# Second half of the adjacency transposed by DMA (GpSimd cast, SBUF-to-SBUF transpose on the sync queue), with adjT re-laid by row chunk and the output buffer folded into xs

A Trainium2 kernel in raw Bass, reviewed for correctness before it was run.

## The reference

~~~python
import numpy as np
import jax
import jax.numpy as jnp
def _softmax(x, axis=-1):
    return jax.nn.softmax(x, axis=axis)
def _gelu(x):
    return jax.nn.gelu(x, approximate=True)
def _silu(x):
    return jax.nn.silu(x)
def _sigmoid(x):
    return jax.nn.sigmoid(x)
def _layernorm(x, axis=-1, eps=1e-05):
    m = jnp.mean(x, axis=axis, keepdims=True)
    v = jnp.var(x, axis=axis, keepdims=True)
    return (x - m) / jnp.sqrt(v + eps)
def _scatter_add(tgt, idx, src, axis=0):
    return tgt.at[idx].add(src)
def _segment_sum(src, seg, n):
    return jax.ops.segment_sum(src, seg, n)
kernel_name = 'mk_adj_resnorm_d2_adj_r2_de5e19'
def setup_inputs(seed: int=0):
    np.random.seed(seed)
    _w = jnp.asarray
    def _rec_inputs():
        import jax
        import jax.numpy as jnp
        _gk = jax.random.key(seed)
        x = -9.806e-05 + 1 * jax.random.normal(jax.random.fold_in(_gk, 1), (2048, 64), jnp.float32)
        _a = jax.random.bernoulli(jax.random.fold_in(_gk, 2), 0.000976562, (2048, 2048))
        _af = _a.astype(jnp.float32)
        adj = _af
        return (x, adj)
    x, adj = _rec_inputs()
    def _L0_gnn_setup():
        import jax, jax.numpy as jnp
        import numpy as np
        N, D_IN, D_OUT = (4096, 64, 64)
        MAX_NEIGH = 100
        DECAY = 0.5
        key = jax.random.key(seed)
        k1, k2, k3, k4 = jax.random.split(key, 4)
        stdv = 1.0 / np.sqrt(D_OUT)
        inputs = {'input': jax.random.normal(k1, (N, D_IN), dtype=jnp.float32), 'adj': jax.random.randint(k2, (N, N), 0, 2).astype(jnp.float32), 'weight': jax.random.uniform(k3, (D_IN, D_OUT), minval=-stdv, maxval=stdv, dtype=jnp.float32), 'bias': jax.random.uniform(k4, (D_OUT,), minval=-stdv, maxval=stdv, dtype=jnp.float32)}
        return inputs
    _L0_gnn_all = _L0_gnn_setup()
    _L0_gnn_in = {k: v for k, v in _L0_gnn_all.items() if k in ('weight', 'bias')}
    del _L0_gnn_all
    def _L1_gnn_setup():
        import jax, jax.numpy as jnp
        import numpy as np
        N, D_IN, D_OUT = (8192, 64, 64)
        AVG_DEG = 32.0
        L2_EPS = 1e-12
        key = jax.random.key(seed)
        kx, ka, kw, kb = jax.random.split(key, 4)
        X = jax.random.normal(kx, (N, D_IN), dtype=jnp.float32)
        adj = (jax.random.uniform(ka, (N, N)) < AVG_DEG / N).astype(jnp.float32)
        bound = 1.0 / np.sqrt(2 * D_IN)
        W = jax.random.uniform(kw, (2 * D_IN, D_OUT), dtype=jnp.float32, minval=-bound, maxval=bound)
        b = jax.random.uniform(kb, (D_OUT,), dtype=jnp.float32, minval=-bound, maxval=bound)
        return {'X': X, 'adj': adj, 'W': W, 'b': b}
    _L1_gnn_all = _L1_gnn_setup()
    _L1_gnn_in = {k: v for k, v in _L1_gnn_all.items() if k in ('W', 'b')}
    del _L1_gnn_all
    return {'x': x, 'adj': adj, 'L0_gnn_weight': _L0_gnn_in['weight'], 'L0_gnn_bias': _L0_gnn_in['bias'], 'L1_gnn_W': _L1_gnn_in['W'], 'L1_gnn_b': _L1_gnn_in['b']}
def reference(x, adj, L0_gnn_weight, L0_gnn_bias, L1_gnn_W, L1_gnn_b):
    import jax
    import jax.numpy as jnp
    def _L0_gnn_ref(input, adj, weight, bias):
        import jax, jax.numpy as jnp
        import numpy as np
        N, D_IN, D_OUT = (4096, 64, 64)
        MAX_NEIGH = 100
        DECAY = 0.5
        support = input @ weight
        mask = (adj != 0).astype(support.dtype)
        rank = jnp.cumsum(mask, axis=1)
        deg = rank[:, -1:]
        k = jnp.minimum(deg, float(MAX_NEIGH))
        pos = rank - (deg - k)
        w = mask * jnp.where(pos > 0, DECAY ** (k - pos), 0.0)
        out = w @ support + bias
        return out
    def _L1_gnn_ref(X, adj, W, b):
        import jax, jax.numpy as jnp
        import numpy as np
        N, D_IN, D_OUT = (8192, 64, 64)
        AVG_DEG = 32.0
        L2_EPS = 1e-12
        deg = jnp.clip(jnp.sum(adj, axis=1, keepdims=True) + 1.0, 1.0, None)
        h_neigh = (adj @ X + X) / deg
        concat = jnp.concatenate([X, h_neigh], axis=1)
        z = concat @ W + b
        out = jax.nn.relu(z)
        norm = jnp.linalg.norm(out, axis=1, keepdims=True)
        return out / jnp.maximum(norm, L2_EPS)
    x = _layernorm(x + _L0_gnn_ref(x, adj, L0_gnn_weight, L0_gnn_bias), axis=-1)
    x = _layernorm(x + _L1_gnn_ref(x, adj, L1_gnn_W, L1_gnn_b), axis=-1)
    return x
_drawn_inputs = setup_inputs
def setup_inputs(seed=0):
    import zlib
    import numpy as np
    out = dict(_drawn_inputs(seed))
    spreads = {}
    factors = {'L1_gnn_b': 3.942}
    for name, (base, spread) in spreads.items():
        noise = np.random.default_rng([zlib.crc32(name.encode()), seed]).standard_normal(out[name].shape)
        drawn = base * np.exp(spread * noise) if base else spread * noise
        out[name] = jnp.asarray(drawn.astype(out[name].dtype))
    for name, factor in factors.items():
        out[name] = (out[name] * factor).astype(out[name].dtype)
    return out
~~~

## The kernel before

This version passed the check below.

~~~python
from contextlib import ExitStack
import concourse.bass as bass
from concourse import mybir
P = 128
N, D = 2048, 64
NB = N // P
PARTS = 3
PD = PARTS * D
CH = 512
RT = CH // P
PAIRS = N // (2 * CH)
QB = 4
UNITS = 2 * NB // QB
RING = 8
WRING = 4
LAG = 3
PT = 2 * RT
SECOND = NB
FINISH = SECOND + LAG + 1
TS = 256
NEIGH = 100
EXP1 = 128
LN_EPS = 1e-5
SS_MIN = 1e-24
SUP_SCALE = 2.0 ** (127 - NEIGH)
LAYER1 = [(0, 0), (0, 1), (1, 0), (0, 2), (0, 3), (1, 1), (0, 4), (1, 2), (0, 5), (1, 3), (1, 4), (1, 5)]
LAST = 1
ALU = mybir.AluOpType
ACT = mybir.ActivationFunctionType
AX_X = mybir.AxisListType.X
F32 = mybir.dt.float32
BF16 = mybir.dt.bfloat16
I16 = mybir.dt.int16
def build(nc, x, adj, w0, b0, w1, b1, out):
    with ExitStack() as ctx:
        def sb(name, shape, dt):
            return ctx.enter_context(nc.sbuf_tensor(name, shape, dt))
        def psum(name, shape, dt):
            return ctx.enter_context(nc.psum_tensor(name, shape, dt))
        def sem(name):
            return ctx.enter_context(nc.semaphore(name))
        stage = sb("stage", [P, RING, RT, QB * P], F32)
        adjT = sb("adjT", [P, NB, N], BF16)
        wts = sb("wts", [P, 2, WRING, CH], BF16)
        xs = sb("xs", [P, NB, D], F32)
        xb = sb("xb", [P, NB, D], F32)
        xT = sb("xT", [P, NB // 2, P], F32)
        sup32 = sb("sup32", [P, NB, D], F32)
        left32 = sb("left32", [P, NB, D], F32)
        sup = sb("sup", [P, NB, PD], BF16)
        x1 = sb("x1", [P, NB, D], F32)
        x1T = sb("x1T", [P, PT // 2, P], F32)
        yu = sb("yu", [P, NB, 2, D], F32)
        ysp = sb("ysp", [P, NB, PD + 2], BF16)
        suffix = sb("suffix", [P, P], BF16)
        rest = sb("rest", [P, P], BF16)
        ident16 = sb("ident16", [P, P], BF16)
        ident32 = sb("ident32", [P, P], F32)
        wd0 = sb("wd0", [P, 2, D], F32)
        wd1 = sb("wd1", [P, 2, 2, D], F32)
        b0row = sb("b0row", [P, D], F32)
        b1row = sb("b1row", [P, D], F32)
        t0 = sb("t0", [P, 2 * PT, D], F32)
        t1 = sb("t1", [P, 2 * PT, D], F32)
        t2 = sb("t2", [P, 2 * PT, D], F32)
        var = sb("var", [P, 2, 2 * PT], F32)
        root = sb("root", [P, 2, 2 * PT], F32)
        small = sb("small", [P, 4, 2 * PT], F32)
        outs = sb("outs", [P, NB, D], F32)
        acc = psum("acc", [P, PT, TS], F32)
        tmp = psum("tmp", [P, 2, CH], F32)
        cnt = psum("cnt", [P, 2, CH], F32)
        agg = [cnt[:, :, :].rearrange("p b (h n) -> p (b h) n", h=2), acc[:, 0:RT, :], acc[:, RT:PT, :],
               tmp[:, :, :].rearrange("p b (h n) -> p (b h) n", h=2)]
        x_loaded = [sem(f"x_loaded{h}") for h in range(2)]
        w0_loaded = sem("w0_loaded")
        par_loaded = sem("par_loaded")
        adj_loaded = [sem(f"adj_loaded{i}") for i in range(RING)]
        wd_zeroed = sem("wd_zeroed")
        zeroed = sem("zeroed")
        ident32_ready = sem("ident32_ready")
        consts = sem("consts")
        xT_done = sem("xT_done")
        xT_ready = sem("xT_ready")
        sup_done = sem("sup_done")
        sup_steps = sem("sup_steps")
        sup_left = sem("sup_left")
        biased = sem("biased")
        scaled = sem("scaled")
        added = sem("added")
        squared = sem("squared")
        normed = sem("normed")
        summed = sem("summed")
        centred = sem("centred")
        spreads = sem("spreads")
        sup_ready = sem("sup_ready")
        tmp_full = sem("tmp_full")
        tmp_read = sem("tmp_read")
        cnt_done = [sem(f"cnt_done{i}") for i in range(2)]
        w_ready = [sem(f"w_ready{i}") for i in range(2)]
        w_used = [sem(f"w_used{i}") for i in range(2)]
        acc_read = sem("acc_read")
        x1_ready = sem("x1_ready")
        y_ready = sem("y_ready")
        diag_ready = sem("diag_ready")
        agg_done = sem("agg_done")
        chain = sem("chain")
        to_root = sem("to_root")
        rooted = sem("rooted")
        out_ready = sem("out_ready")
        stored = sem("stored")
        groups = [(p, NB // 2 - 1 - k, c) for p in range(PAIRS) for k in range(NB // 2) for c in range(2)]
        fills = []
        for i, g in enumerate(groups):
            if i == FINISH + 5:
                fills += [("x1T", 0)]
            if i == FINISH + 6:
                fills += [("yu", 0, 0), ("yu", 0, 1)]
            fills.append(("adj", g))
        fills += [("x1T", 1), ("yu", 1, 0), ("yu", 1, 1)]
        number = {f: i for i, f in enumerate(fills)}
        def unit(p, bp, c):
            return p * UNITS + (NB // QB - 1 - bp // 2) * 2 + c
        def nth(p, b):
            return p * NB + NB - 1 - b
        x_v = x.rearrange("(t p) d -> p t d", p=P)
        out_v = out.rearrange("(t p) d -> p t d", p=P)
        adj_v = adj.rearrange("(c r p) (q n) -> c q p r n", r=RT, p=P, n=QB * P)
        block = ctx.enter_context(nc.Block())
        @block.sync
        def _(sp):
            for h in (1, 0):
                sp.dma_start(xs[:, h * PT:(h + 1) * PT, :], x_v[:, h * PT:(h + 1) * PT, :]).then_inc(x_loaded[h], 16)
            for p in range(PAIRS):
                for q in range(NB // QB):
                    for c in range(2):
                        u = p * UNITS + 2 * q + c
                        if u >= RING:
                            v = u - RING
                            old = (v // UNITS, 2 * (NB // QB - 1 - v % UNITS // 2), v % 2)
                            sp.wait_ge(tmp_full, number[("adj", old)] + 1)
                        sp.dma_start(stage[:, u % RING, :, :],
                                     adj_v[2 * p + c, NB // QB - 1 - q]).then_inc(adj_loaded[u % RING], 16)
            for g in range(2):
                sp.wait_ge(out_ready, g + 1)
                sp.dma_start(out_v[:, g * PT:(g + 1) * PT, :],
                             outs[:, g * PT:(g + 1) * PT, :]).then_inc(stored, 16)
            sp.wait_ge(stored, 32)
        @block.gpsimd
        def _(pool):
            nc.gpsimd.memset(ident32[:], 0.0).then_inc(zeroed, 1)
            nc.gpsimd.memset(ident16[:], 0.0).then_inc(zeroed, 1)
            nc.gpsimd.memset(suffix[:], -float(EXP1)).then_inc(zeroed, 1)
            nc.gpsimd.memset(rest[:], -float(EXP1)).then_inc(zeroed, 1)
            def select(t, op, fill, s=1):
                return nc.gpsimd.affine_select(out=t[:, :], in_=t[:, :], compare_op=op, fill=fill, base=0,
                                               pattern=[[-s, P]], channel_multiplier=s)
            pool.wait_ge(zeroed, 4)
            select(ident32, ALU.not_equal, 1.0).then_inc(ident32_ready, 1)
            select(ident16, ALU.not_equal, 1.0).then_inc(consts, 1)
            pool.wait_ge(consts, 1)
            select(suffix, ALU.is_ge, 0.0).then_inc(consts, 1)
            select(rest, ALU.is_ge, 0.0, -1).then_inc(consts, 1)
            pool.wait_ge(consts, 3)
            select(suffix, ALU.not_equal, float(EXP1 * NEIGH)).then_inc(consts, 1)
            select(rest, ALU.not_equal, -float(EXP1 * (NEIGH + 1))).then_inc(consts, 1)
            nc.gpsimd.memset(ysp[:, :, PD:PD + 2], 1.0).then_inc(consts, 1)
            for p in range(PAIRS):
                for c in range(2):
                    pool.wait_ge(cnt_done[c], (p + 1) * NB)
                for b in range(p * PT, (p + 1) * PT):
                    d = adjT[:, b, b * P:(b + 1) * P]
                    nc.gpsimd.tensor_tensor(d, d, ident16[:, :], ALU.add).then_inc(diag_ready, 1)
                pool.wait_ge(tmp_read, number[("yu", p, 1)] + 1)
                u = yu[:, p * PT:(p + 1) * PT, 1, :]
                nc.gpsimd.tensor_tensor(u, u, b1row[:, :].unsqueeze(1).to_broadcast([P, PT, D]),
                                        ALU.add).then_inc(biased, 1)
            pool.wait_ge(biased, PAIRS)
            for g, step in LAYER1:
                v = slice(PT * g, PT * g + PT)
                if step == 0:
                    pool.wait_ge(scaled, g + 1)
                    nc.gpsimd.tensor_tensor(t0[:, v, :], t0[:, v, :], yu[:, v, 1, :], ALU.add).then_inc(added, 1)
                if step == 2 and g < LAST:
                    pool.wait_ge(normed, g + 1)
                    nc.gpsimd.tensor_tensor(t0[:, v, :], t0[:, v, :], x1[:, v, :], ALU.add).then_inc(summed, 1)
        @block.scalar
        def _(act):
            act.wait_ge(wd_zeroed, 2)
            for h in range(2):
                act.dma_start(wd0[h * D:(h + 1) * D, h, :], w0).then_inc(w0_loaded, 16)
            act.dma_start(b0row[:, :], b0.partition_broadcast(P)).then_inc(par_loaded, 16)
            act.dma_start(b1row[:, :], b1.partition_broadcast(P)).then_inc(par_loaded, 16)
            for h in range(2):
                act.dma_start(wd1[h * D:(h + 1) * D, h, 0, :], w1[D:2 * D, :]).then_inc(par_loaded, 16)
                act.dma_start(wd1[h * D:(h + 1) * D, h, 1, :], w1[0:D, :]).then_inc(par_loaded, 16)
            for k, h in enumerate((1, 0)):
                act.wait_ge(xT_done, k + 1)
                nc.scalar.copy(xT[:, 4 * h:4 * h + 4, :],
                               acc[:, 2 * h:2 * h + 2, :].rearrange("p a (b n) -> p (a b) n", n=P)).then_inc(xT_ready, 1)
            for k, h in enumerate((1, 0)):
                v = slice(h * PT, (h + 1) * PT)
                act.wait_ge(sup_done, k + 1)
                nc.scalar.activation(sup32[:, v, :], acc[:, 4 + 2 * h:6 + 2 * h, :].rearrange("p a (b d) -> p (a b) d", d=D),
                                     ACT.Copy, scale=SUP_SCALE).then_inc(sup_steps, 1)
                act.wait_ge(sup_steps, 3 * k + 1)
                nc.scalar.copy(sup[:, v, 0:D], sup32[:, v, :]).then_inc(sup_steps, 1)
                act.wait_ge(sup_left, k + 1)
                nc.scalar.copy(sup[:, v, D:2 * D], left32[:, v, :]).then_inc(sup_steps, 1)
            def take_root(n, k, v):
                act.wait_ge(to_root, n + 1)
                nc.scalar.activation(root[:, k, v], var[:, k, v], ACT.Sqrt).then_inc(rooted, 1)
            for p in range(PAIRS):
                for b in reversed(range(NB)):
                    for c in range(2):
                        n = nth(p, b)
                        act.wait_ge(cnt_done[c], n + 1)
                        if n >= WRING:
                            act.wait_ge(w_used[c], n - WRING + 1)
                        nc.scalar.activation(wts[:, c, b % WRING, :].bitcast(I16), cnt[:, c, :],
                                             ACT.Relu).then_inc(w_ready[c], 1)
                    if p == 1 and b == NB - 3 - LAG:
                        take_root(0, 0, slice(0, PT))
            take_root(1, 0, slice(0, PT))
            n = 2
            for g, step in LAYER1:
                v = slice(PT * g, PT * g + PT)
                if step == 0:
                    act.wait_ge(added, g + 1)
                    nc.scalar.activation(t1[:, v, :], t0[:, v, :], ACT.Relu).then_inc(squared, 1)
                    act.wait_ge(squared, 2 * g + 1)
                    nc.scalar.activation(t2[:, v, :], t1[:, v, :], ACT.Square).then_inc(squared, 1)
                if step == 1 or step == 4:
                    take_root(n, 1 if step == 1 else 0, v)
                    n += 1
                if step == 3:
                    act.wait_ge(centred, g + 1)
                    nc.scalar.activation(t1[:, v, :], t2[:, v, :], ACT.Square).then_inc(spreads, 1)
        @block.vector
        def _(dve):
            steps = [0]
            def link(ins):
                steps[0] += 1
                ins.then_inc(chain, 1)
                dve.wait_ge(chain, steps[0])
            roots = [0]
            def tmp_bank(f):
                n = number[f]
                dve.wait_ge(tmp_full, n + 1)
                return tmp[:, n % 2, :]
            def spread(v):
                return v.unsqueeze(2).to_broadcast([P, v.shape[1], D])
            def inverse_root(k, v):
                roots[0] += 1
                dve.wait_ge(rooted, roots[0])
                y, h = small[:, 2, v], small[:, 3, v]
                link(nc.vector.reciprocal(y, root[:, k, v]))
                link(nc.vector.tensor_tensor(h, y, y, ALU.mult))
                link(nc.vector.scalar_tensor_tensor(out=h, in0=h, scalar=-0.5, in1=var[:, k, v],
                                                    op0=ALU.mult, op1=ALU.mult))
                link(nc.vector.scalar_tensor_tensor(out=h, in0=h, scalar=1.5, in1=y, op0=ALU.add, op1=ALU.mult))
                return spread(h)
            def center(v):
                link(nc.vector.reduce_sum(small[:, 0, v], t0[:, v, :], AX_X))
                link(nc.vector.scalar_tensor_tensor(out=t2[:, v, :], in0=spread(small[:, 0, v]), scalar=-1.0 / D,
                                                    in1=t0[:, v, :], op0=ALU.mult, op1=ALU.add))
            def variance(k, v):
                link(nc.vector.tensor_tensor(t1[:, v, :], t2[:, v, :], t2[:, v, :], ALU.mult))
                link(nc.vector.reduce_sum(small[:, 1, v], t1[:, v, :], AX_X))
                nc.vector.tensor_scalar(var[:, k, v], small[:, 1, v], 1.0 / D, LN_EPS,
                                        ALU.mult, ALU.add).then_inc(to_root, 1)
            def finish_layer0(p, step):
                v, w = slice(0, PT), slice(p * PT, (p + 1) * PT)
                if step == 0:
                    for c in range(2):
                        dve.wait_ge(w_used[c], (p + 1) * NB)
                        sums = acc[:, c * RT:(c + 1) * RT, 0:PD].rearrange("p t (k d) -> p t d k", k=PARTS)
                        nc.vector.reduce_sum(t0[:, c * RT:(c + 1) * RT, :], sums, AX_X).then_inc(acc_read, 1)
                if step == 1:
                    dve.wait_ge(acc_read, 2 * p + 2)
                    link(nc.vector.tensor_tensor(t0[:, v, :], t0[:, v, :], xb[:, w, :], ALU.add))
                    center(v)
                if step == 2:
                    variance(0, v)
                if step == 4:
                    r = inverse_root(0, v)
                    nc.vector.tensor_tensor(x1[:, w, :], t2[:, v, :], r, ALU.mult).then_inc(x1_ready, 1)
                if step == 5:
                    bank = tmp_bank(("x1T", p))
                    nc.vector.tensor_copy(x1T[:, :, :], bank.rearrange("p (k n) -> p k n", k=4)).then_inc(tmp_read, 1)
                if step == 6:
                    for h in range(2):
                        bank = tmp_bank(("yu", p, h))
                        t = p * PT + h * RT
                        nc.vector.tensor_copy(yu[:, t:t + RT, :, :],
                                              bank.rearrange("p (t s d) -> p t s d", t=RT, s=2)).then_inc(tmp_read, 1)
                    dve.wait_ge(tmp_read, number[("yu", p, 1)] + 1)
                if step == 7:
                    link(nc.vector.tensor_copy(ysp[:, w, 0:D], yu[:, w, 0, :]))
                    link(nc.vector.tensor_tensor(t0[:, v, :], yu[:, w, 0, :], ysp[:, w, 0:D], ALU.subtract))
                    link(nc.vector.tensor_copy(ysp[:, w, D:2 * D], t0[:, v, :]))
                    nc.vector.tensor_tensor(ysp[:, w, 2 * D:3 * D], t0[:, v, :], ysp[:, w, D:2 * D],
                                            ALU.subtract).then_inc(y_ready, 1)
            nc.vector.memset(wd0[:], 0.0).then_inc(wd_zeroed, 1)
            nc.vector.memset(wd1[:], 0.0).then_inc(wd_zeroed, 1)
            for i, g in enumerate(groups):
                p, bp, c = g
                if i in (1, 3):
                    k = i // 2
                    v = slice((1 - k) * PT, (2 - k) * PT)
                    dve.wait_ge(sup_steps, 3 * k + 2)
                    nc.vector.tensor_tensor(left32[:, v, :], sup32[:, v, :], sup[:, v, 0:D],
                                            ALU.subtract).then_inc(sup_left, 1)
                    dve.wait_ge(sup_steps, 3 * k + 3)
                    nc.vector.tensor_tensor(sup[:, v, 2 * D:3 * D], left32[:, v, :], sup[:, v, D:2 * D],
                                            ALU.subtract).then_inc(sup_ready, 1)
                if i == 6:
                    dve.wait_ge(par_loaded, 16 * 6)
                    dve.wait_ge(x_loaded[0], 16)
                    dve.wait_ge(x_loaded[1], 16)
                    link(nc.vector.tensor_tensor(xb[:, :, :], xs[:, :, :],
                                                 b0row[:, :].unsqueeze(1).to_broadcast([P, NB, D]), ALU.add))
                if i >= FINISH:
                    finish_layer0(0, i - FINISH)
                bank = tmp_bank(("adj", g))
                i0 = (2 * p + c) * CH
                nc.vector.tensor_copy(adjT[:, 2 * bp:2 * bp + 2, i0:i0 + CH],
                                      bank.bitcast(BF16).rearrange("p (k n) -> p k n", k=2)).then_inc(tmp_read, 1)
            for step in range(8):
                finish_layer0(1, step)
            def layer1(g, step):
                v = slice(PT * g, PT * g + PT)
                a, b, c = t0[:, v, :], t1[:, v, :], t2[:, v, :]
                if step == 0:
                    for q in (2 * g, 2 * g + 1):
                        u = slice(RT * q, RT * q + RT)
                        dve.wait_ge(agg_done, q + 1)
                        nc.vector.tensor_scalar(small[:, 2, u], agg[q][:, :, PD], 1.0, None,
                                                ALU.max).then_inc(chain, 1)
                        nc.vector.reduce_sum(t0[:, u, :], agg[q][:, :, 0:PD].rearrange("p t (k d) -> p t d k", k=PARTS),
                                             AX_X).then_inc(chain, 1)
                    steps[0] += 4
                    dve.wait_ge(chain, steps[0])
                    link(nc.vector.reciprocal(small[:, 3, v], small[:, 2, v]))
                    nc.vector.tensor_tensor(a, a, spread(small[:, 3, v]), ALU.mult).then_inc(scaled, 1)
                if step == 1:
                    dve.wait_ge(squared, 2 * g + 2)
                    link(nc.vector.reduce_sum(small[:, 0, v], c, AX_X))
                    nc.vector.tensor_scalar(var[:, 1, v], small[:, 0, v], SS_MIN, None, ALU.max).then_inc(to_root, 1)
                if step == 2:
                    r = inverse_root(1, v)
                    nc.vector.tensor_tensor(a, b, r, ALU.mult).then_inc(normed, 1)
                if step == 3:
                    if g == LAST:
                        dve.wait_ge(normed, g + 1)
                        link(nc.vector.tensor_tensor(a, a, x1[:, v, :], ALU.add))
                    else:
                        dve.wait_ge(summed, g + 1)
                    link(nc.vector.reduce_sum(small[:, 0, v], a, AX_X))
                    nc.vector.scalar_tensor_tensor(out=c, in0=spread(small[:, 0, v]), scalar=-1.0 / D, in1=a,
                                                   op0=ALU.mult, op1=ALU.add).then_inc(centred, 1)
                if step == 4:
                    dve.wait_ge(spreads, g + 1)
                    link(nc.vector.reduce_sum(small[:, 1, v], b, AX_X))
                    nc.vector.tensor_scalar(var[:, 0, v], small[:, 1, v], 1.0 / D, LN_EPS,
                                            ALU.mult, ALU.add).then_inc(to_root, 1)
                if step == 5:
                    dve.wait_ge(centred, g + 1)
                    r = inverse_root(0, v)
                    nc.vector.tensor_tensor(outs[:, v, :], c, r, ALU.mult).then_inc(out_ready, 1)
            for g, step in LAYER1:
                layer1(g, step)
        @block.tensor
        def _(pe):
            def tmp_bank(f):
                n = number[f]
                if n >= 2:
                    pe.wait_ge(tmp_read, n - 1)
                return tmp[:, n % 2, :]
            def transpose_adj(i):
                p, bp, c = groups[i]
                u = unit(p, bp, c)
                pe.wait_ge(adj_loaded[u % RING], 16 * (u // RING + 1))
                bank = tmp_bank(("adj", groups[i])).bitcast(BF16)
                halves = stage[:, u % RING, :, :].bitcast(BF16)
                for k in range(2):
                    for r in range(RT):
                        j0 = ((2 * bp + k) % QB) * P
                        last = nc.tensor.transpose(bank[:, k * CH + r * P:k * CH + (r + 1) * P],
                                                   halves[:, r, 2 * j0 + 1:2 * (j0 + P):2], ident16[:, :])
                last.then_inc(tmp_full, 1)
            def count(p, b, c):
                n = nth(p, b)
                i0 = (2 * p + c) * CH
                if n >= 1:
                    pe.wait_ge(w_ready[c], n)
                pe.wait_ge(tmp_read, number[("adj", (p, b // 2, c))] + 1)
                if b < NB - 1:
                    nc.tensor.matmul(cnt[:, c, :], rest[:, :], adjT[:, b + 1, i0:i0 + CH], start=False, stop=False,
                                     skip_group_check=True)
                nc.tensor.matmul(cnt[:, c, :], suffix[:, :], adjT[:, b, i0:i0 + CH], start=(b == NB - 1), stop=True,
                                 skip_group_check=True).then_inc(cnt_done[c], 1)
            def weigh(p, b, c):
                n = nth(p, b)
                pe.wait_ge(w_ready[c], n + 1)
                if p == 0 and b in (NB - 1, PT - 1):
                    pe.wait_ge(sup_ready, 1 if b >= PT else 2)
                if b == NB - 1 and p > 0:
                    pe.wait_ge(acc_read, 2 * (p - 1) + c + 1)
                for r in range(RT):
                    last = nc.tensor.matmul(acc[:, c * RT + r, 0:PD], wts[:, c, b % WRING, r * P:(r + 1) * P],
                                            sup[:, b, :], start=(b == NB - 1 and r % 2 == 0), stop=(b == 0),
                                            skip_group_check=True)
                last.then_inc(w_used[c], 1)
            def transpose_x1(p):
                pe.wait_ge(x1_ready, p + 1)
                bank = tmp_bank(("x1T", p))
                for k in range(4):
                    t = p * PT + 2 * k
                    last = nc.tensor.transpose(bank[:, k * P:(k + 1) * P],
                                               x1[:, t:t + 2, :].rearrange("p t d -> p (t d)"), ident32[:, :])
                last.then_inc(tmp_full, 1)
            def multiply_x1(p):
                pe.wait_ge(par_loaded, 16 * 6)
                pe.wait_ge(tmp_read, number[("x1T", p)] + 1)
                for h in range(2):
                    bank = tmp_bank(("yu", p, h))
                    for k in range(2):
                        last = nc.tensor.matmul(bank[:, k * TS:(k + 1) * TS], x1T[:, 2 * h + k, :],
                                                wd1[:, :, :, :].rearrange("p t s d -> p (t s d)"),
                                                start=True, stop=True)
                    last.then_inc(tmp_full, 1)
            def aggregate(g, half):
                for r in range(RT):
                    t = g * RT + r
                    for b in range(half * PT, half * PT + PT):
                        last = nc.tensor.matmul(agg[g][:, r, 0:PD + 1], adjT[:, b, t * P:(t + 1) * P],
                                                ysp[:, b, 0:PD + 1], start=(b == 0 and r % 2 == 0),
                                                stop=(b == NB - 1), skip_group_check=True)
                if half == 1:
                    last.then_inc(agg_done, 1)
            pe.wait_ge(ident32_ready, 1)
            for n, h in enumerate((1, 0)):
                pe.wait_ge(x_loaded[h], 16)
                for k in range(4):
                    t = h * PT + 2 * k
                    last = nc.tensor.transpose(acc[:, 2 * h + k // 2, (k % 2) * P:(k % 2 + 1) * P],
                                               xs[:, t:t + 2, :].rearrange("p t d -> p (t d)"), ident32[:, :])
                last.then_inc(xT_done, 1)
            pe.wait_ge(consts, 1)
            transpose_adj(0)
            pe.wait_ge(w0_loaded, 32)
            for n, h in enumerate((1, 0)):
                pe.wait_ge(xT_ready, n + 1)
                for k in range(4):
                    last = nc.tensor.matmul(acc[:, 4 + 2 * h + k // 2, (k % 2) * P:(k % 2 + 1) * P],
                                            xT[:, 4 * h + k, :], wd0[:, :, :].rearrange("p t d -> p (t d)"),
                                            start=True, stop=True)
                last.then_inc(sup_done, 1)
            transpose_adj(1)
            pe.wait_ge(consts, 6)
            blocks = [(p, b) for p in range(PAIRS) for b in reversed(range(NB))]
            for n, (p, b) in enumerate(blocks):
                for c in range(2):
                    count(p, b, c)
                    if n >= LAG:
                        weigh(*blocks[n - LAG], c)
                    if c == 0 and n + 2 < len(groups):
                        if n + 2 == FINISH + 5:
                            transpose_x1(0)
                        if n + 2 == FINISH + 6:
                            multiply_x1(0)
                        transpose_adj(n + 2)
            for n in range(len(blocks) - LAG, len(blocks)):
                weigh(*blocks[n], 0)
                weigh(*blocks[n], 1)
            pe.wait_ge(y_ready, 1)
            pe.wait_ge(diag_ready, PT)
            aggregate(0, 0)
            pe.wait_ge(acc_read, 2 * PAIRS)
            aggregate(1, 0)
            aggregate(2, 0)
            transpose_x1(1)
            multiply_x1(1)
            pe.wait_ge(tmp_read, len(fills))
            aggregate(3, 0)
            pe.wait_ge(y_ready, 2)
            pe.wait_ge(diag_ready, NB)
            for g in range(NB // RT):
                aggregate(g, 1)
_INS = ['x', 'adj', 'L0_gnn_weight', 'L0_gnn_bias', 'L1_gnn_W', 'L1_gnn_b']
_OUTS = [((N, D), 'float32')]
def kernel(**inputs):
    import numpy as _np
    import concourse.bacc as _bacc
    from concourse import mybir as _mybir
    from concourse.bass_utils import run_bass_kernel_spmd as _run
    nc = _bacc.Bacc("TRN2", target_bir_lowering=False, num_devices=1)
    arrays, args = {}, []
    for name in _INS:
        a = _np.ascontiguousarray(inputs[name])
        arrays[f"in_{name}_dram"] = a
        args.append(nc.dram_tensor(f"in_{name}_dram", a.shape, _mybir.dt.from_np(a.dtype), kind="ExternalInput").ap())
    for i, (shape, dtype) in enumerate(_OUTS):
        dt = _mybir.dt.from_np(_np.dtype(dtype))
        args.append(nc.dram_tensor(f"out_{i}_dram", shape, dt, kind="ExternalOutput").ap())
    build(nc, *args)
    r = _run(nc, [arrays], core_ids=[0])
    return r.results[0]["out_0_dram"]
~~~

## The change

The rows of the second pair no longer go through PE transposes and VectorE copies out of PSUM. GpSimd casts each staged fp32 unit to bf16 in a two-slot buffer `nat`, and the sync queue transposes that slot straight into `adjT`. `adjT` becomes `[P, 2 * PAIRS, NB, CH]`, so that one unit's destination is contiguous. `outs` is dropped and the result is written over the dead `xs`, which pays for `nat`.

~~~diff
--- before.py
+++ after.py
@@ -12,8 +12,10 @@
 QB = 4
 UNITS = 2 * NB // QB
 RING = 8
 WRING = 4
+NAT = 2
+BEHIND = 2
 LAG = 3
 PT = 2 * RT
 SECOND = NB
 FINISH = SECOND + LAG + 1
@@ -39,9 +41,10 @@
             return ctx.enter_context(nc.psum_tensor(name, shape, dt))
         def sem(name):
             return ctx.enter_context(nc.semaphore(name))
         stage = sb("stage", [P, RING, RT, QB * P], F32)
-        adjT = sb("adjT", [P, NB, N], BF16)
+        adjT = sb("adjT", [P, 2 * PAIRS, NB, CH], BF16)
+        nat = sb("nat", [P, NAT, QB, RT, P], BF16)
         wts = sb("wts", [P, 2, WRING, CH], BF16)
         xs = sb("xs", [P, NB, D], F32)
         xb = sb("xb", [P, NB, D], F32)
         xT = sb("xT", [P, NB // 2, P], F32)
@@ -65,9 +68,8 @@
         t2 = sb("t2", [P, 2 * PT, D], F32)
         var = sb("var", [P, 2, 2 * PT], F32)
         root = sb("root", [P, 2, 2 * PT], F32)
         small = sb("small", [P, 4, 2 * PT], F32)
-        outs = sb("outs", [P, NB, D], F32)
         acc = psum("acc", [P, PT, TS], F32)
         tmp = psum("tmp", [P, 2, CH], F32)
         cnt = psum("cnt", [P, 2, CH], F32)
         agg = [cnt[:, :, :].rearrange("p b (h n) -> p (b h) n", h=2), acc[:, 0:RT, :], acc[:, RT:PT, :],
@@ -75,8 +77,10 @@
         x_loaded = [sem(f"x_loaded{h}") for h in range(2)]
         w0_loaded = sem("w0_loaded")
         par_loaded = sem("par_loaded")
         adj_loaded = [sem(f"adj_loaded{i}") for i in range(RING)]
+        nat_ready = sem("nat_ready")
+        turned = [sem(f"turned{i}") for i in range(UNITS)]
         wd_zeroed = sem("wd_zeroed")
         zeroed = sem("zeroed")
         ident32_ready = sem("ident32_ready")
         consts = sem("consts")
@@ -115,9 +119,10 @@
             if i == FINISH + 5:
                 fills += [("x1T", 0)]
             if i == FINISH + 6:
                 fills += [("yu", 0, 0), ("yu", 0, 1)]
-            fills.append(("adj", g))
+            if g[0] == 0:
+                fills.append(("adj", g))
         fills += [("x1T", 1), ("yu", 1, 0), ("yu", 1, 1)]
         number = {f: i for i, f in enumerate(fills)}
         def unit(p, bp, c):
             return p * UNITS + (NB // QB - 1 - bp // 2) * 2 + c
@@ -130,8 +135,14 @@
         @block.sync
         def _(sp):
             for h in (1, 0):
                 sp.dma_start(xs[:, h * PT:(h + 1) * PT, :], x_v[:, h * PT:(h + 1) * PT, :]).then_inc(x_loaded[h], 16)
+            def turn(k):
+                b = QB * (NB // QB - 1 - k // 2)
+                sp.wait_ge(nat_ready, k + 1)
+                sp.dma_start_transpose(
+                    out=adjT[:, 2 + k % 2, b:b + QB, :].rearrange("p b (r n) -> p (b r) n", n=P),
+                    in_=nat[:, k % NAT, :, :, :].rearrange("p b r n -> p (b r n)")).then_inc(turned[k], 16)
             for p in range(PAIRS):
                 for q in range(NB // QB):
                     for c in range(2):
                         u = p * UNITS + 2 * q + c
@@ -140,12 +151,16 @@
                             old = (v // UNITS, 2 * (NB // QB - 1 - v % UNITS // 2), v % 2)
                             sp.wait_ge(tmp_full, number[("adj", old)] + 1)
                         sp.dma_start(stage[:, u % RING, :, :],
                                      adj_v[2 * p + c, NB // QB - 1 - q]).then_inc(adj_loaded[u % RING], 16)
+                        if u >= UNITS + BEHIND:
+                            turn(u - UNITS - BEHIND)
+            for k in range(UNITS - BEHIND, UNITS):
+                turn(k)
             for g in range(2):
                 sp.wait_ge(out_ready, g + 1)
                 sp.dma_start(out_v[:, g * PT:(g + 1) * PT, :],
-                             outs[:, g * PT:(g + 1) * PT, :]).then_inc(stored, 16)
+                             xs[:, g * PT:(g + 1) * PT, :]).then_inc(stored, 16)
             sp.wait_ge(stored, 32)
         @block.gpsimd
         def _(pool):
             nc.gpsimd.memset(ident32[:], 0.0).then_inc(zeroed, 1)
@@ -164,13 +179,20 @@
             pool.wait_ge(consts, 3)
             select(suffix, ALU.not_equal, float(EXP1 * NEIGH)).then_inc(consts, 1)
             select(rest, ALU.not_equal, -float(EXP1 * (NEIGH + 1))).then_inc(consts, 1)
             nc.gpsimd.memset(ysp[:, :, PD:PD + 2], 1.0).then_inc(consts, 1)
+            for k in range(UNITS):
+                u = UNITS + k
+                pool.wait_ge(adj_loaded[u % RING], 16 * (u // RING + 1))
+                if k >= NAT:
+                    pool.wait_ge(turned[k - NAT], 16)
+                nc.gpsimd.tensor_copy(nat[:, k % NAT, :, :, :],
+                                      stage[:, u % RING, :, :].rearrange("p r (b n) -> p b r n", n=P)).then_inc(nat_ready, 1)
             for p in range(PAIRS):
                 for c in range(2):
                     pool.wait_ge(cnt_done[c], (p + 1) * NB)
                 for b in range(p * PT, (p + 1) * PT):
-                    d = adjT[:, b, b * P:(b + 1) * P]
+                    d = adjT[:, b // RT, b, b % RT * P:(b % RT + 1) * P]
                     nc.gpsimd.tensor_tensor(d, d, ident16[:, :], ALU.add).then_inc(diag_ready, 1)
                 pool.wait_ge(tmp_read, number[("yu", p, 1)] + 1)
                 u = yu[:, p * PT:(p + 1) * PT, 1, :]
                 nc.gpsimd.tensor_tensor(u, u, b1row[:, :].unsqueeze(1).to_broadcast([P, PT, D]),
@@ -321,11 +343,12 @@
                     link(nc.vector.tensor_tensor(xb[:, :, :], xs[:, :, :],
                                                  b0row[:, :].unsqueeze(1).to_broadcast([P, NB, D]), ALU.add))
                 if i >= FINISH:
                     finish_layer0(0, i - FINISH)
+                if p > 0:
+                    continue
                 bank = tmp_bank(("adj", g))
-                i0 = (2 * p + c) * CH
-                nc.vector.tensor_copy(adjT[:, 2 * bp:2 * bp + 2, i0:i0 + CH],
+                nc.vector.tensor_copy(adjT[:, 2 * p + c, 2 * bp:2 * bp + 2, :],
                                       bank.bitcast(BF16).rearrange("p (k n) -> p k n", k=2)).then_inc(tmp_read, 1)
             for step in range(8):
                 finish_layer0(1, step)
             def layer1(g, step):
@@ -366,9 +389,9 @@
                                             ALU.mult, ALU.add).then_inc(to_root, 1)
                 if step == 5:
                     dve.wait_ge(centred, g + 1)
                     r = inverse_root(0, v)
-                    nc.vector.tensor_tensor(outs[:, v, :], c, r, ALU.mult).then_inc(out_ready, 1)
+                    nc.vector.tensor_tensor(xs[:, v, :], c, r, ALU.mult).then_inc(out_ready, 1)
             for g, step in LAYER1:
                 layer1(g, step)
         @block.tensor
         def _(pe):
@@ -390,16 +413,18 @@
                                                    halves[:, r, 2 * j0 + 1:2 * (j0 + P):2], ident16[:, :])
                 last.then_inc(tmp_full, 1)
             def count(p, b, c):
                 n = nth(p, b)
-                i0 = (2 * p + c) * CH
                 if n >= 1:
                     pe.wait_ge(w_ready[c], n)
-                pe.wait_ge(tmp_read, number[("adj", (p, b // 2, c))] + 1)
+                if p == 0:
+                    pe.wait_ge(tmp_read, number[("adj", (p, b // 2, c))] + 1)
+                else:
+                    pe.wait_ge(turned[2 * (NB // QB - 1 - b // QB) + c], 16)
                 if b < NB - 1:
-                    nc.tensor.matmul(cnt[:, c, :], rest[:, :], adjT[:, b + 1, i0:i0 + CH], start=False, stop=False,
+                    nc.tensor.matmul(cnt[:, c, :], rest[:, :], adjT[:, 2 * p + c, b + 1, :], start=False, stop=False,
                                      skip_group_check=True)
-                nc.tensor.matmul(cnt[:, c, :], suffix[:, :], adjT[:, b, i0:i0 + CH], start=(b == NB - 1), stop=True,
+                nc.tensor.matmul(cnt[:, c, :], suffix[:, :], adjT[:, 2 * p + c, b, :], start=(b == NB - 1), stop=True,
                                  skip_group_check=True).then_inc(cnt_done[c], 1)
             def weigh(p, b, c):
                 n = nth(p, b)
                 pe.wait_ge(w_ready[c], n + 1)
@@ -433,9 +458,9 @@
             def aggregate(g, half):
                 for r in range(RT):
                     t = g * RT + r
                     for b in range(half * PT, half * PT + PT):
-                        last = nc.tensor.matmul(agg[g][:, r, 0:PD + 1], adjT[:, b, t * P:(t + 1) * P],
+                        last = nc.tensor.matmul(agg[g][:, r, 0:PD + 1], adjT[:, g, b, r * P:(r + 1) * P],
                                                 ysp[:, b, 0:PD + 1], start=(b == 0 and r % 2 == 0),
                                                 stop=(b == NB - 1), skip_group_check=True)
                 if half == 1:
                     last.then_inc(agg_done, 1)
@@ -469,9 +494,10 @@
                         if n + 2 == FINISH + 5:
                             transpose_x1(0)
                         if n + 2 == FINISH + 6:
                             multiply_x1(0)
-                        transpose_adj(n + 2)
+                        if n + 2 < NB:
+                            transpose_adj(n + 2)
             for n in range(len(blocks) - LAG, len(blocks)):
                 weigh(*blocks[n], 0)
                 weigh(*blocks[n], 1)
             pe.wait_ge(y_ready, 1)
~~~

## The check

The check is the build for the chip, then a run in the instruction-level simulator with its race detector on. The run must end, and the outputs must be finite and agree with the reference within bounds. The ways it can end:

A. it passes
B. a data race: two accesses to the same memory (SBUF, PSUM or DRAM) that nothing orders, a PSUM bank conflict among them
C. a semaphore race: a wait that different increments can meet, or an increment or clear that is not ordered with a wait and can change what the wait sees
D. deadlock or hang: instructions wait on each other for ever, whether the build finds the cycle, the simulator stops, or the run times out
E. NaN or inf turns up in an output or on the way
F. wrong values: finite, but they differ from the reference by more than the check allows
G. a read of memory that was never written or still holds another tile's data, or an access out of bounds
H. the build refuses the kernel: no space, an operand or instruction that the hardware rules do not allow, or a check of the builder such as low-precision accumulation
I. the chip stops the program with an error

## The review, before the run

**Space.** Per partition, `stage` and `adjT` take 65536 bytes each, and `nat` and `wts` 8192 each. With everything else the total is 210752 bytes. The Trainium skill's SBUF page gives about 208 KiB usable, which is 212992. It fits with about 2 KiB spare; keeping `outs` would have overflowed.

**Layout.** `nat[i, s, b, r, n]` holds adj[(2+c)\*512 + r\*128 + i, (block b)\*128 + n]. The source is viewed as `[128, 2048]` and the destination as `[128, 16, 128]`. If output block k is the transpose of source columns 128k to 128k+127, then `adjT[j, 2+c, b, r*128+i]` is correct. This relies on the three-dimensional output convention of `dma_start_transpose`. The dtype is bf16, there are 128 partitions, the destination is SBUF and the issuer is SP, which meets the limits on the skill's DMA page. Only SP transposes, so no second transpose stream exists.

**`fills` and `tmp`.** There are now 16 adj fills, then x1T0 = 16, yu0 = 17 and 18, x1T1 = 19, yu1 = 20 and 21. PE issues them in that order: `transpose_adj` 0 to 15 by n = 13, x1 at n = 23, yu at n = 24. VectorE drains them in the same order, skipping p > 0 through `continue`. `tmp_read` reaches 22 = `len(fills)`, which releases `aggregate(3, 0)`. Bank reuse still waits for `tmp_read >= n - 1`.

**`stage`.** Units 8 to 15 reuse slots 0 to 7 after the `tmp_full` of the old unit's last group. GpSimd waits for `adj_loaded` = 32. Nothing reloads a slot afterwards.

**`nat` and `turned`.** GpSimd copy k waits for `turned[k - NAT]`, and SP transpose k waits for `nat_ready >= k + 1`. SP order is L8 L9 L10 T0 L11 T1 … L15 T5 T6 T7. Tk needs L(8+k) and T(k-2), both earlier. The loads depend only on p = 0 PE work, so there is no cycle. Each transpose has its own semaphore.

**`adjT` readers.** `count(1, b, c)` waits for `turned[2 * (NB // QB - 1 - b // QB) + c]`. Block b+1 was covered by the previous call. The diagonal add waits for `cnt_done`, which follows those waits. Its index `b // RT, b, b % RT * P` and the `adjT[:, g, b, r * P:...]` of `aggregate` match the new layout.

**`xs` as output.** PE's reads of `xs` precede `xT_done`, which reaches VectorE through ScalarE, `sup_done` and `sup_steps`. VectorE's own read into `xb` is linked. The store waits for `out_ready`.

**Progress of layer 0.** `finish_layer0(0, 0)` needs `w_used` = 16, reached at n = 18, before PE asks for `acc_read` at n = 19. ScalarE's first root comes after n = 21, and PE needs `x1_ready` at n = 23. No cycle.

**Numerics.** The entries are 0 and 1, exact in bf16, and the diagonal is at most 2. `nat` is fully written before use.

**Least trusted place.** The removed p = 1 copies also ordered VectorE against itself. The last instruction of `finish_layer0(0, 7)` reads `t0` and increments `y_ready` without `link`. `finish_layer0(1, 0)` then writes `t0` after `w_used >= 32`. Previously PE had waited for the `tmp_read` of copies issued after step 7, so `w_used` carried that order back.

Now PE observes `y_ready` only after all `weigh` calls, so no semaphore orders that read and write. Only VectorE's in-order execution does. The hazard is write-after-read on one engine. The skill's VectorE page warns of same-engine read-after-write, and every such pair here is still linked or waited. In time the two instructions are several PE blocks apart. A detector that demands a semaphore for write-after-read on one engine would report a race; one that credits the in-order stream would not. The second doubt is the transpose's output convention or a builder check on it.

Chances: A 60%, B 18%, C 1%, D 3%, E 1%, F 8%, G 1%, H 7%, I 1%.

Forecast: A

## The result

The version failed with a data race.

~~~text
RaceCondition: Single-core race (core 0)
WRITE(t0) without proper synchronization with prior op READ(t0) which is DVE instruction #43, but this WRITE is only synchronized with DVE instructions through #42.
Prior Instruction I-499 : DVE TensorTensor wait:S[chain]>=13 out=[dt.bfloat16@ysp_set+128:[[3104, 128], [194, 8], [1, 64]]] in=[dt.float32@t0_set:[[1024, 128], [1, 512]], dt.bfloat16@ysp_set+64:[[3104, 128], [194, 8], [1, 64]]] op=AluOpType.subtract  update:S[y_ready]++1
Current Instruction I-501 : DVE TensorReduce wait:S[w_used0]>=32 out=[dt.float32@t0_set:[[1024, 128], [1, 256]]] in=[dt.float32@acc_set:[[2048, 128], [256, 4], [1, 64], [64, 3]]] op=AluOpType.add axis=AxisListType.X  update:S[acc_read]++1
~~~

## The repair

A later version passed the same check. Against the failing version:

~~~diff
--- before.py
+++ after.py
@@ -294,6 +294,8 @@
             def finish_layer0(p, step):
                 v, w = slice(0, PT), slice(p * PT, (p + 1) * PT)
                 if step == 0:
+                    if p > 0:
+                        dve.wait_ge(y_ready, p)
                     for c in range(2):
                         dve.wait_ge(w_used[c], (p + 1) * NB)
                         sums = acc[:, c * RT:(c + 1) * RT, 0:PD].rearrange("p t (k d) -> p t d k", k=PARTS)
~~~

## Why

**The pair.** The prior instruction, I-499, is the last instruction of `finish_layer0(0, 7)`. It subtracts `ysp[:, w, D:2 * D]` from `t0[:, v, :]` and ends in `.then_inc(y_ready, 1)`. The current one, I-501, is the first `reduce_sum(t0[:, c * RT:(c + 1) * RT, :], sums, AX_X)` of `finish_layer0(1, 0)`: it waits for `w_used0` at 32 and writes 256 elements of `t0`. The hazard is a write after a read on one engine.

**The count.** VectorE instructions up to that point are:

- 2 memsets, 16 pair-0 copies, 4 `left32`/`sup` subtractions and 1 `xb` add, which is 23;
- layer-0 steps 0, 1, 2, 4, 5, 6 and 7, with 2, 3, 3, 5, 1, 2 and 4, which is 20.

The total is 43, so #43 is the step-7 subtraction. The links number 1 (`xb`) + 3 + 2 + 4 + 3 = 13. That is the `S[chain]>=13` in the message, and the thirteenth is incremented by #42. VectorE has therefore waited for itself through #42 and no further.

**What used to order #43.** Step 7 runs at i = FINISH + 7 = 27. Before the change, the copies of groups 27 to 31 followed it and incremented `tmp_read`. Group 27 is (1, 2, 1) with fill number 30. So `count(1, 5, 1)` waited for `tmp_read` at 31, behind the copy that comes after #43. The 32nd increment of `w_used[0]` came from a later `weigh`, so a wait on it carried that order back to VectorE.

**What the change removed.** The lines `if p > 0: continue` drop those copies. In `count`, `pe.wait_ge(turned[2 * (NB // QB - 1 - b // QB) + c], 16)` replaces the `tmp_read` wait for pair 1. PE's last `tmp_read` waits inside the loop are now those of `multiply_x1(0)`, at 17 at most, which reach only the step-5 copy. `pe.wait_ge(y_ready, 1)` stands after every `weigh`. Hence `w_used` at 32 says nothing about #43.

**The repair.** `dve.wait_ge(y_ready, p)` with p = 1 waits for the increment that #43 itself makes on completion. It is the only increment that can have happened by then, since the second comes from `finish_layer0(1, 7)`. It cannot deadlock, because #43 stands earlier in VectorE's own stream. Standing before the `for c` loop, it also orders the second `reduce_sum`, which writes the other half of the same region. `if p > 0` only spares the first pass, which has no earlier step 7. This adds the missing order and does not merely quiet the checker. The repair has no other lines.

The transpose, `nat`, the new `adjT` layout and the use of `xs` for output were left as they were, and the repaired version passed, so none of them caused a failure under this check.

**Not settled.** The message does not state why the detector gives in-order VectorE execution no credit here. It shows only that it does not.

## On a chip

Probably only the checker objects: the skill's pages call the VectorE queue strict FIFO, and the stale results measured on its VectorE page are reads after writes, not this write after a read. That page also says a next instruction that is not held may start before the earlier one has drained, so it promises no safety. No chip run is shown.

## The review in hindsight

The review named the right pair and the right lost path: "Now PE observes `y_ready` only after all `weigh` calls, so no semaphore orders that read and write." It still forecast A and gave B 18%.

Its sentence on the two kinds of detector was right as a conditional, and so was the remark that the two instructions are "several PE blocks apart". The step that went wrong is the weighing: the chances treat the detector that credits the in-order stream as much the likelier one. Distance in time orders nothing for a race detector, and whether in-order issue counts was left open.

The passing code leaned the other way. The corresponding reuse of `t0` after pair 1 is ordered by semaphores: `finish_layer0(1, 7)` increments `y_ready`, PE does `pe.wait_ge(y_ready, 2)`, and VectorE waits for `agg_done` before `layer1` writes `t0`. Likewise `small[:, 0, v]`, read by an unlinked `tensor_scalar` in `layer1` step 1, is written again in step 3 only after `to_root`, `rooted` and `normed` have gone round. No same-engine reuse without a semaphore path had been pointed to in the version that passed, so there was no ground for assuming that the detector would accept one. With the missing order already proved, B deserved to lead.

## What to carry to other kernels

When a change removes instructions that increment a semaphore, list every order that went through those increments, including orders that had nothing to do with the data moved. Here copies out of PSUM also carried the release of a scratch buffer. Here the race detector reported a write after a read on one VectorE queue, where no semaphore chain covered the reader's completion. Where a scratch buffer is reused, check that the next writer's waits cover the completion of every earlier reader, readers on the writer's own engine included. A wait on a reader's own increment, at a count that cannot be reached without that reader, is easier to check than a path through another engine.
